# Rescheduling a hand-synchronised adaLN attention and MLP block: setup order, late waits for the second MLP weight, and earlier transposes and copies within each batch step

A Trainium2 kernel in raw Bass, reviewed for correctness before it was run.

## The reference

~~~python
import numpy as np
import jax
import jax.numpy as jnp
def _softmax(x, axis=-1):
    return jax.nn.softmax(x, axis=axis)
def _gelu(x):
    return jax.nn.gelu(x, approximate=True)
def _silu(x):
    return jax.nn.silu(x)
def _sigmoid(x):
    return jax.nn.sigmoid(x)
def _layernorm(x, axis=-1, eps=1e-05):
    m = jnp.mean(x, axis=axis, keepdims=True)
    v = jnp.var(x, axis=axis, keepdims=True)
    return (x - m) / jnp.sqrt(v + eps)
def _scatter_add(tgt, idx, src, axis=0):
    return tgt.at[idx].add(src)
def _segment_sum(src, seg, n):
    return jax.ops.segment_sum(src, seg, n)
kernel_name = 'mk_cond_seq_d1_seqx_r4_ce6ba9'
def setup_inputs(seed: int=0):
    np.random.seed(seed)
    _w = jnp.asarray
    def _rec_inputs():
        import jax
        import jax.numpy as jnp
        _rk = jax.random.key(seed)
        x = -0.000125 + 0.9999 * jax.random.normal(jax.random.fold_in(_rk, 1), (8, 256, 256), jnp.float32)
        _lenS = 256 - jax.random.randint(jax.random.fold_in(_rk, 7), (8,), 0, max(1, 256 // 4) + 1, jnp.int32)
        _lenS2 = 256 - jax.random.randint(jax.random.fold_in(_rk, 8), (8,), 0, max(1, 256 // 4) + 1, jnp.int32)
        cond_1024 = 0.000887014 + 1.03683 * jax.random.normal(jax.random.fold_in(_rk, 11), (8, 256), jnp.float32)
        return (x, cond_1024)
    x, cond_1024 = _rec_inputs()
    def _L0_cond_setup():
        import jax, jax.numpy as jnp
        import numpy as np
        EPS = 1e-06
        WINDOW = 256
        NUM_HEADS = 16
        def _layernorm(x):
            mu = jnp.mean(x, axis=-1, keepdims=True)
            var = jnp.mean(jnp.square(x - mu), axis=-1, keepdims=True)
            return (x - mu) * jax.lax.rsqrt(var + EPS)
        def _windowed_attn(h, w_qkv, b_qkv, w_proj, b_proj):
            B, T, C = h.shape
            H = NUM_HEADS
            d = C // H
            Nw = T // WINDOW
            qkv = h @ w_qkv + b_qkv
            qkv = qkv.reshape(B, Nw, WINDOW, 3, H, d)
            q, k, v = (qkv[..., 0, :, :], qkv[..., 1, :, :], qkv[..., 2, :, :])
            scores = jnp.einsum('bnihd,bnjhd->bnhij', q, k) * d ** (-0.5)
            attn = jax.nn.softmax(scores, axis=-1)
            out = jnp.einsum('bnhij,bnjhd->bnihd', attn, v).reshape(B, T, C)
            return out @ w_proj + b_proj
        key = jax.random.key(seed)
        ks = jax.random.split(key, 16)
        B, T, C = (2, 4096, 256)
        Dff = 4 * C
        s = lambda fan_in: 1.0 / np.sqrt(fan_in)
        inp = {'x': jax.random.normal(ks[0], (B, T, C), jnp.float32), 'c': jax.random.normal(ks[1], (B, C), jnp.float32), 'w_qkv': jax.random.normal(ks[2], (C, 3 * C), jnp.float32) * s(C), 'b_qkv': jnp.zeros((3 * C,), jnp.float32), 'w_proj': jax.random.normal(ks[3], (C, C), jnp.float32) * s(C), 'b_proj': jnp.zeros((C,), jnp.float32), 'w_ada': jax.random.normal(ks[4], (C, 6 * C), jnp.float32) * s(C), 'b_ada': jnp.zeros((6 * C,), jnp.float32), 'w1': jax.random.normal(ks[5], (C, Dff), jnp.float32) * s(C), 'b1': jnp.zeros((Dff,), jnp.float32), 'w2': jax.random.normal(ks[6], (Dff, C), jnp.float32) * s(Dff), 'b2': jnp.zeros((C,), jnp.float32)}
        return inp
    _L0_cond_all = _L0_cond_setup()
    _L0_cond_in = {k: v for k, v in _L0_cond_all.items() if k in ('w_qkv', 'b_qkv', 'w_proj', 'b_proj', 'w_ada', 'b_ada', 'w1', 'b1', 'w2', 'b2')}
    del _L0_cond_all
    return {'x': x, 'cond_1024': cond_1024, 'L0_cond_w_qkv': _L0_cond_in['w_qkv'], 'L0_cond_b_qkv': _L0_cond_in['b_qkv'], 'L0_cond_w_proj': _L0_cond_in['w_proj'], 'L0_cond_b_proj': _L0_cond_in['b_proj'], 'L0_cond_w_ada': _L0_cond_in['w_ada'], 'L0_cond_b_ada': _L0_cond_in['b_ada'], 'L0_cond_w1': _L0_cond_in['w1'], 'L0_cond_b1': _L0_cond_in['b1'], 'L0_cond_w2': _L0_cond_in['w2'], 'L0_cond_b2': _L0_cond_in['b2']}
def reference(x, cond_1024, L0_cond_w_qkv, L0_cond_b_qkv, L0_cond_w_proj, L0_cond_b_proj, L0_cond_w_ada, L0_cond_b_ada, L0_cond_w1, L0_cond_b1, L0_cond_w2, L0_cond_b2):
    import jax
    import jax.numpy as jnp
    def _L0_cond_ref(x, c, w_qkv, b_qkv, w_proj, b_proj, w_ada, b_ada, w1, b1, w2, b2):
        import jax, jax.numpy as jnp
        import numpy as np
        EPS = 1e-06
        WINDOW = 256
        NUM_HEADS = 16
        def _layernorm(x):
            mu = jnp.mean(x, axis=-1, keepdims=True)
            var = jnp.mean(jnp.square(x - mu), axis=-1, keepdims=True)
            return (x - mu) * jax.lax.rsqrt(var + EPS)
        def _windowed_attn(h, w_qkv, b_qkv, w_proj, b_proj):
            B, T, C = h.shape
            H = NUM_HEADS
            d = C // H
            Nw = T // WINDOW
            qkv = h @ w_qkv + b_qkv
            qkv = qkv.reshape(B, Nw, WINDOW, 3, H, d)
            q, k, v = (qkv[..., 0, :, :], qkv[..., 1, :, :], qkv[..., 2, :, :])
            scores = jnp.einsum('bnihd,bnjhd->bnhij', q, k) * d ** (-0.5)
            attn = jax.nn.softmax(scores, axis=-1)
            out = jnp.einsum('bnhij,bnjhd->bnihd', attn, v).reshape(B, T, C)
            return out @ w_proj + b_proj
        mod = jax.nn.silu(c) @ w_ada + b_ada
        C = x.shape[-1]
        shift_msa, scale_msa, gate_msa, shift_mlp, scale_mlp, gate_mlp = [mod[:, i * C:(i + 1) * C][:, None, :] for i in range(6)]
        h = _layernorm(x)
        h = h * (1.0 + scale_msa) + shift_msa
        h = _windowed_attn(h, w_qkv, b_qkv, w_proj, b_proj)
        x = x + h * gate_msa
        h = _layernorm(x)
        h = h * (1.0 + scale_mlp) + shift_mlp
        h = jax.nn.gelu(h @ w1 + b1, approximate=True) @ w2 + b2
        x = x + h * gate_mlp
        return x
    x = _L0_cond_ref(x, cond_1024, L0_cond_w_qkv, L0_cond_b_qkv, L0_cond_w_proj, L0_cond_b_proj, L0_cond_w_ada, L0_cond_b_ada, L0_cond_w1, L0_cond_b1, L0_cond_w2, L0_cond_b2)
    return x
_drawn_inputs = setup_inputs
def setup_inputs(seed=0):
    import zlib
    import numpy as np
    out = dict(_drawn_inputs(seed))
    spreads = {'L0_cond_b_qkv': (0.0, 0.1),
     'L0_cond_b_proj': (0.0, 0.1),
     'L0_cond_b_ada': (0.0, 0.1),
     'L0_cond_b1': (0.0, 0.1),
     'L0_cond_b2': (0.0, 0.1)}
    factors = {}
    for name, (base, spread) in spreads.items():
        noise = np.random.default_rng([zlib.crc32(name.encode()), seed]).standard_normal(out[name].shape)
        drawn = base * np.exp(spread * noise) if base else spread * noise
        out[name] = jnp.asarray(drawn.astype(out[name].dtype))
    for name, factor in factors.items():
        out[name] = (out[name] * factor).astype(out[name].dtype)
    return out
~~~

## The kernel before

This version passed the check below.

Parts that the change does not touch are left out, as marked.

~~~python
import concourse.bass as bass
from concourse import mybir
from contextlib import ExitStack
F32 = mybir.dt.float32
F32R = mybir.dt.float32r
ALU = mybir.AluOpType
ACT = mybir.ActivationFunctionType
AX = mybir.AxisListType
P = 128
EPS = 1e-6
ZROW = 48
TENSOR_STEPS = ["cond_T", "bias_T", "mod_T", "qkv_bias", "gate_rows", "proj_bias", "mlp_bias"]
SCALAR_STEPS = ["exp_cond", "wqkv_hi", "wp_hi", "w1_hi", "w2_hi"]
VECTOR_STEPS = ["plus_one", "recip", "silu", "bias_T", "mod_msa", "mod_mlp", "scale_msa", "scale_mlp",
                "wqkv_lo", "qkv_bias", "gate_rows", "proj_bias", "gate_proj_bias", "gate_mlp_bias",
                "wp_lo", "mlp_bias"]
POOL_STEPS = ["minus_half", "eps", "ident_zero", "ident", "v_zero0", "v_zero1", "v_one0", "v_one1", "q_stack0", "k_stack0",
              "q_stack1", "k_stack1", "zero_rows", "w1_lo", "w2_lo"]
def done(steps, name):
    return steps.index(name) + 1
def adaln_block_kernel(nc, x, cond, w_qkv, b_qkv, w_proj, b_proj, w_ada, b_ada, w1, b1, w2, b2, out):
    B, T, C = x.shape
    F = w1.shape[1]
    H = 16
    D = C // H
    SCALE = float(D) ** -0.5
    KC = C // P
    NT = T // P
    FT = F // P
    HG = 4
    NCH = (H // HG) * NT
    NMX = (H // 2) * NT
    NF1 = FT // 2
    assert D == 16 and KC == 2 and NT == 2 and B % 2 == 0 and B >= 6
    R_ADA, R_QKV, R_B1 = 0, 6 * KC, 9 * KC
    NROW = R_B1 + FT
    SHIFT1, SCALE1, SHIFT2, SCALE2 = 0, KC, 3 * KC, 4 * KC
    qk_scr = nc.dram_tensor("qk_scratch", [4, C, T], F32, kind="Internal").ap()
    gate_scr = nc.dram_tensor("gate_scratch", [B, 4 * C], F32, kind="Internal").ap()
    max_scr = nc.dram_tensor("max_scratch", [2, 2, H, T], F32, kind="Internal").ap()
    ctx = ExitStack()
    with ctx:
        def sb(name, shape, dt=F32):
            return ctx.enter_context(nc.sbuf_tensor(name, shape, dt))
        def sem(name):
            return ctx.enter_context(nc.semaphore(name))
# ... lines 47 to 112 left out
        ps = ctx.enter_context(nc.psum_tensor("ps", [P, 8, 512], F32))
        def halves(bank):
            return ps[:, bank, :].rearrange("p (a n) -> p a n", a=2)
        s_cond, s_bias, s_wada, s_wqkv, s_wp, s_rowb, s_w1, s_w2 = (
# ... lines 117 to 132 left out
        DX = 16
        N_STACK = 7 * DX
        N_SCR = 4 * DX
        x_b = x.rearrange("b (t p) c -> b p t c", p=P)
        out_b = out.rearrange("b (t p) c -> b p t c", p=P)
        HEAD_START = {
# ... lines 139 to 147 left out
        block = ctx.enter_context(nc.Block())
        def first(b):
            return isinstance(b, int) and b == 0
        def batches(engine, step):
# ... lines 152 to 159 left out
        def _(sp):
            head_start("sp", sp)
            def of(dram, b):
                return dram[b] if isinstance(b, int) else dram[bass.ds(b, 1)].rearrange("a p t c -> (a p) t c")
            def load_x(b):
                if not (isinstance(b, int) and b == 0):
                    sp.wait_ge(v_xn1, b * NT)
                sp.dma_start(x_in[:, :, :], of(x_b, b)).then_inc(s_xin, DX)
            def load_gates(b, n, s_g):
                gate_b = gate_scr[bass.ds(b, 1), :] if not isinstance(b, int) else gate_scr[b:b + 1, :]
                sp.dma_start(gates[:, 2 * n:2 * n + 2, :].rearrange("p s c -> p (s c)"),
                             gate_b[:, 2 * C * n:2 * C * (n + 1)].broadcast_to([P, 2 * C])).then_inc(s_g, DX)
            def store(b):
                sp.wait_ge(p_y, b * NT + (NT + NT))
                sp.dma_start(of(out_b, b), result[:, :, :]).then_inc(s_out, DX)
            def stack(b, par):
                if isinstance(b, int) and b == 0:
                    sp.wait_ge(p_set, done(POOL_STEPS, "k_stack0"))
                    sp.wait_ge(p_set, done(POOL_STEPS, "zero_rows"))
                    for r in range(2):
                        sp.dma_start(max_scr[1, r], zero_rows[:, :]).then_inc(s_zscr, DX)
                    sp.wait_ge(s_zscr, 2 * DX)
                elif isinstance(b, int) and b == 1:
                    sp.wait_ge(p_set, done(POOL_STEPS, "k_stack1"))
                if not (isinstance(b, int) and b == 0):
                    sp.wait_ge(s_stack, b * N_STACK)
                sp.wait_ge(a_qk, b * 4 + 4)
                sp.wait_ge(v_qk, b * 4 + 4)
                for n, t in enumerate((qk_hi, qk_lo)):
                    for m in range(2):
                        sp.dma_start(qk_scr[2 * m + n].rearrange("(k p) t -> p k t", p=P),
                                     t[:, KC * m:KC * (m + 1), :].bitcast(F32)).then_inc(s_qkscr, DX)
                if not (isinstance(b, int) and b < 2):
                    sp.wait_ge(t_st, (b - 1) * NCH)
                sp.dma_start(q_stack[par][ZROW:ZROW + 2, :, :].bitcast(F32), max_scr[1]).then_inc(s_stack, DX)
                sp.wait_ge(s_qkscr, b * N_SCR + N_SCR)
                for dst, pieces in ((q_stack[par], (0, 1, 0)), (k_stack[par], (2, 2, 3))):
                    for r, piece in enumerate(pieces):
                        sp.dma_start(dst[D * r:D * (r + 1), :, :].bitcast(F32),
                                     qk_scr[piece].rearrange("(h d) t -> d h t", d=D)).then_inc(s_stack, DX)
            def max_rows(b, par):
                sp.wait_ge(a_m, b + 1)
                sp.wait_ge(v_m, b + 1)
                for r, t in enumerate((m_hi, m_lo)):
                    sp.dma_start(max_scr[0, r], t[:, :].bitcast(F32)).then_inc(s_mscr, DX)
                sp.wait_ge(s_mscr, b * 2 * DX + 2 * DX)
                sp.dma_start(q_stack[par][ZROW:ZROW + 2, :, :].bitcast(F32), max_scr[0]).then_inc(s_mrow, DX)
            sp.dma_start(cond_sb, cond).then_inc(s_cond, DX)
            for r0, v in ((R_ADA, b_ada), (R_QKV, b_qkv), (R_B1, b1)):
                n = v.shape[0] // P
                sp.dma_start(bias_rows[r0:r0 + n, :], v.rearrange("(r p) -> r p", p=P)).then_inc(s_bias, DX)
            load_x(0)
            sp.dma_start(wada_raw, w_ada.rearrange("(k p) n -> p k n", p=P)).then_inc(s_wada, DX)
            sp.dma_start(wqkv_raw, w_qkv.rearrange("(k p) n -> p k n", p=P)).then_inc(s_wqkv, DX)
            sp.dma_start(wp_raw, w_proj.rearrange("(k p) n -> p k n", p=P)).then_inc(s_wp, DX)
            for n, v in enumerate((b_ada[2 * C:3 * C], b_ada[5 * C:6 * C], b_proj, b2)):
                sp.dma_start(row_bias[:, n, :], v.rearrange("(a c) -> a c", a=1).broadcast_to([B, C])
                             ).then_inc(s_rowb, DX)
            load_x(1)
            stack(0, 0)
            sp.wait_ge(t_set, done(TENSOR_STEPS, "gate_rows"))
            sp.dma_start(w1_raw, w1.rearrange("(k p) n -> p k n", p=P)).then_inc(s_w1, DX)
            stack(1, 1)
            sp.wait_ge(a_set, done(SCALAR_STEPS, "wqkv_hi"))
            sp.wait_ge(v_set, done(VECTOR_STEPS, "wqkv_lo"))
            sp.dma_start(w2_raw, w2.rearrange("(k p) n -> p k n", p=P)).then_inc(s_w2, DX)
            sp.wait_ge(v_set, done(VECTOR_STEPS, "gate_mlp_bias"))
            sp.dma_start(gate_scr, rows.rearrange("b s c -> b (s c)")).then_inc(s_gscr, DX)
            sp.wait_ge(s_gscr, DX)
            max_rows(0, 0)
            def step(b, par, ahead):
                if ahead == 2:
                    load_x(b + 2)
# ... lines 233 to 235 left out
                if ahead == 2:
                    stack(b + 2, par)
                if ahead >= 1:
                    max_rows(b + 1, 1 - par)
# ... lines 240 to 246 left out
        def _(pe):
            head_start("pe", pe)
            def three(out_ap, a_hi, a_lo, b_hi, b_lo, first, last):
                pe.matmul(out_ap, a_hi, b_hi, start=first, stop=False)
                pe.matmul(out_ap, a_hi, b_lo, start=False, stop=False)
# ... lines 252 to 268 left out
            def v_tiles(b):
# ... lines 270 to 275 left out
                last.then_inc(t_v, 1)
            def max_scores(b, par, s):
                t, hp = s // (H // 2), s % (H // 2)
                if s == 0:
# ... lines 280 to 286 left out
                last.then_inc(t_smax, 1)
            def max_T(b):
                pe.wait_ge(v_max, b * NMX + NMX)
                for t in range(NT):
                    last = pe.transpose(ps[0:H, 5, P * t:P * (t + 1)], neg_max[:, t, :], ident[:, :])
                last.then_inc(t_m, 1)
            def scores(b, par, c):
                g, t = c // NT, c % NT
                if c >= 2:
                    pe.wait_ge(a_exp, b * NCH + (c - 1))
                for u in range(HG):
                    h = HG * g + u
                    last = pe.matmul(halves(2 * (c % 2) + u // 2)[:, u % 2, :],
                                     k_stack[par][:, h, P * t:P * (t + 1)], q_stack[par][:, h, :],
                                     start=True, stop=True)
                last.then_inc(t_st, 1)
            def p_v(b, par, c):
                g, t = c // NT, c % NT
                pe.wait_ge(a_exp, b * NCH + (c + 1))
                for u in range(HG):
                    last = pe.matmul(halves(6 + g // 2)[32 * u:32 * (u + 1), g % 2, :],
                                     v_ext[par][:, t, HG * g + u, :],
                                     probs[:, c % 4, T * u:T * (u + 1)],
                                     start=(t == 0), stop=(t == NT - 1))
                last.then_inc(t_pv, 1)
            def mlp_out(b):
                for f in range(FT):
                    if f % 2 == 0:
                        pe.wait_ge(v_ghi, b * NF1 + (NF1 + f // 2 + 1))
                        pe.wait_ge(p_glo, b * NF1 + (NF1 + f // 2 + 1))
                    for t in range(NT):
                        tt = slice(P * t, P * (t + 1))
                        last = three(ps[:, (6, 4)[t], 0:C], g_hi[:, f, tt], g_lo[:, f, tt],
                                     w2_hi[:, f, :], w2_lo[:, f, :], f == 0, f == FT - 1)
                        if f == FT - 1:
                            last.then_inc(t_f2, 1)
            pe.wait_ge(p_set, done(POOL_STEPS, "ident"))
            pe.wait_ge(s_cond, DX)
            for k in range(KC):
                last = pe.transpose(ps[:, 7, B * k:B * (k + 1)], cond_sb[:, P * k:P * (k + 1)], ident[0:B, 0:B])
            last.then_inc(t_set, 1)
            pe.wait_ge(s_bias, 3 * DX)
            pe.transpose(ps[:, 6, 0:NROW], bias_rows, ident[0:NROW, 0:NROW]).then_inc(t_set, 1)
            pe.wait_ge(v_set, done(VECTOR_STEPS, "silu"))
            pe.wait_ge(s_wada, DX)
            for m in (*range(SHIFT1, SCALE1 + KC), *range(SHIFT2, SCALE2 + KC)):
# ... lines 333 to 336 left out
            norm_T(0)
            pe.wait_ge(v_set, done(VECTOR_STEPS, "mod_msa"))
            pe.wait_ge(s_wqkv, DX)
            for m in range(3 * KC):
# ... lines 341 to 343 left out
            last.then_inc(t_set, 1)
            pe.wait_ge(a_set, done(SCALAR_STEPS, "wqkv_hi"))
            pe.wait_ge(v_set, done(VECTOR_STEPS, "wqkv_lo"))
            qk_tiles(0, 0, 1)
            qk_tiles(0, 1, 0)
# ... lines 349 to 360 left out
            v_tiles(1)
            pe.wait_ge(v_set, done(VECTOR_STEPS, "qkv_bias"))
            pe.wait_ge(s_wp, DX)
            for k in range(KC):
                last = pe.matmul(ps[0:B, 6, 0:C], qkv_bias[:, 2 * KC + k, :], wp_raw[:, k, :],
                                 start=(k == 0), stop=(k == KC - 1))
            last.then_inc(t_set, 1)
            pe.wait_ge(v_set, done(VECTOR_STEPS, "gate_rows"))
            for s in range(NMX):
                max_scores(0, 0, s)
            pe.wait_ge(s_w1, DX)
            for m in range(FT):
                for k in range(KC):
                    last = pe.matmul(ps[:, 7, B * m:B * (m + 1)], w1_raw[:, k, P * m:P * (m + 1)],
                                     mod_T[:, SHIFT2 + k, :], start=(k == 0), stop=(k == KC - 1))
            last.then_inc(t_set, 1)
            max_T(0)
            pe.wait_ge(a_qk, 8)
            pe.wait_ge(v_qk, 8)
            pe.wait_ge(a_set, done(SCALAR_STEPS, "w2_hi"))
            pe.wait_ge(p_set, done(POOL_STEPS, "w2_lo"))
            pe.wait_ge(v_set, done(VECTOR_STEPS, "mlp_bias"))
            pe.wait_ge(a_m, 1)
            pe.wait_ge(v_m, 1)
            def step(b, par, ahead):
                pe.wait_ge(s_mrow, b * DX + DX)
                pe.wait_ge(a_gelu, b * FT + FT)
                pe.wait_ge(a_v, b + 2 if ahead else b + 1)
                for c in range(NCH):
                    scores(b, par, c)
                    if ahead:
                        max_scores(b + 1, 1 - par, 2 * c)
                        max_scores(b + 1, 1 - par, 2 * c + 1)
                    if c:
                        p_v(b, par, c - 1)
                p_v(b, par, NCH - 1)
                if ahead == 2:
                    norm_T(b + 2)
                pe.wait_ge(a_oraw, b + 1)
                pe.wait_ge(v_oraw, b + 1)
                for t in range(NT):
                    for g in range(H // HG):
                        last = pe.transpose(ps[:, 2 + t, P * g:P * (g + 1)], o_raw[:, g, P * t:P * (t + 1)],
                                            ident[:, :])
                last.then_inc(t_ot, 1)
                if ahead == 2:
                    qk_tiles(b + 2, 0, 1)
                pe.wait_ge(v_otok, b + 1)
                for k in range(KC):
                    for t in range(NT):
                        last = pe.transpose(halves(6)[:, k, P * t:P * (t + 1)], o_tok[:, t, P * k:P * (k + 1)],
                                            ident[:, :])
                last.then_inc(t_ot2, 1)
                if ahead == 2:
# ... lines 415 to 417 left out
                for t in range(NT):
                    for k in range(KC):
                        tt = slice(P * t, P * (t + 1))
                        last = three(halves(7)[:, t, :], oT_hi[:, k, tt], oT_lo[:, k, tt],
                                     wp_hi[:, k, :], wp_lo[:, k, :], k == 0, k == KC - 1)
                last.then_inc(t_proj, 1)
                if ahead == 2:
                    v_tiles(b + 2)
                if ahead:
                    max_T(b + 1)
                if not first(b):
                    mlp_out(b - 1)
                pe.wait_ge(v_xn2, b * NT + NT)
                for k in range(KC):
                    for t in range(NT):
                        last = pe.transpose(halves(3)[:, k, P * t:P * (t + 1)], xn[:, t, P * k:P * (k + 1)],
                                            ident[:, :])
                last.then_inc(t_h2, 1)
                if ahead == 2:
                    pe.wait_ge(a_qk, b * 4 + 12)
                    pe.wait_ge(v_qk, b * 4 + 12)
                if ahead:
                    pe.wait_ge(a_m, b + 2)
                    pe.wait_ge(v_m, b + 2)
                pe.wait_ge(v_y, b * NT + NT)
                pe.wait_ge(a_h2, b * KC + KC)
                pe.wait_ge(v_h2, b * KC + KC)
                for f in range(FT):
                    for k in range(KC):
                        ff = slice(P * f, P * (f + 1))
                        last = three(halves((0, 1, 4, 5)[f // 2])[:, f % 2, :], w1_hi[:, k, ff],
                                     w1_lo[:, k, ff], h2_hi[:, k, :], h2_lo[:, k, :], k == 0, k == KC - 1)
                    if f % 2:
                        last.then_inc(t_f1, 1)
            batches(pe, step)
            pe.wait_ge(a_gelu, B * FT + 6)
            mlp_out(B - 1)
        @block.scalar
        def _(act):
            head_start("act", act)
            def of(b):
                return bass.ds(b, 1) if not isinstance(b, int) else slice(b, b + 1)
            def h1_part(b):
                act.wait_ge(t_h1, b + 1)
                if not (isinstance(b, int) and b == 0):
                    act.wait_ge(t_v, b)
                for k in range(KC):
                    act.activation(h1_hi[:, k, :], halves(0)[:, k, :], ACT.Copy,
                                   scale=mod_T[:, SCALE1 + k, of(b)]).then_inc(a_h1, 1)
            def qk_part(b, m):
# ... lines 468 to 470 left out
                for j in range(KC):
                    act.activation(qk_hi[:, KC * m + j, :], halves(1 - m)[:, j, :], ACT.Identity,
                                   bias=qkv_bias[:, KC * m + j, of(b)]).then_inc(a_qk, 1)
            def v_part(b, par):
                act.wait_ge(t_v, b + 1)
                act.activation(v_ext[par][:, :, :, 0:D],
                               halves(2).rearrange("p t (h d) -> p t h d", d=D), ACT.Copy).then_inc(a_v, 1)
            def m_part(b):
                act.wait_ge(t_m, b + 1)
                if not (isinstance(b, int) and b == 0):
                    act.wait_ge(s_mscr, b * 2 * DX)
                act.activation(m_hi[:, :], ps[0:H, 5, 0:T], ACT.Copy).then_inc(a_m, 1)
            act.wait_ge(t_set, done(TENSOR_STEPS, "cond_T"))
            act.activation(exp_c[:, :, :], ps[:, 7, 0:KC * B].rearrange("p (k b) -> p k b", k=KC), ACT.Exp,
                           scale=-1.0).then_inc(a_set, 1)
            act.wait_ge(s_wqkv, DX)
            act.activation(wqkv_hi[:, :, :], wqkv_raw, ACT.Copy).then_inc(a_set, 1)
            act.wait_ge(v_set, done(VECTOR_STEPS, "scale_msa"))
            h1_part(0)
            act.wait_ge(v_set, done(VECTOR_STEPS, "qkv_bias"))
            qk_part(0, 0)
            qk_part(0, 1)
            act.wait_ge(p_set, done(POOL_STEPS, "v_one1"))
            v_part(0, 0)
            h1_part(1)
            qk_part(1, 0)
            qk_part(1, 1)
            v_part(1, 1)
            act.wait_ge(s_wp, DX)
            act.activation(wp_hi[:, :, :], wp_raw, ACT.Copy).then_inc(a_set, 1)
            act.wait_ge(s_w1, DX)
            act.activation(w1_hi[:, :, :], w1_raw, ACT.Copy).then_inc(a_set, 1)
            act.wait_ge(s_w2, DX)
            act.activation(w2_hi[:, :, :], w2_raw, ACT.Copy).then_inc(a_set, 1)
            m_part(0)
            act.wait_ge(v_set, done(VECTOR_STEPS, "mlp_bias"))
            act.wait_ge(p_set, done(POOL_STEPS, "w2_lo"))
            act.wait_ge(t_set, done(TENSOR_STEPS, "mlp_bias"))
            def step(b, par, ahead):
                for c in range(NCH):
                    act.wait_ge(t_st, b * NCH + (c + 1))
                    if c >= 4:
                        act.wait_ge(t_pv, b * NCH + (c - 3))
                    act.activation(probs[:, c % 4, :], ps[:, 2 * (c % 2):2 * (c % 2) + 2, :]
                                   .rearrange("p a n -> p (a n)"), ACT.Exp, scale=SCALE).then_inc(a_exp, 1)
                act.wait_ge(t_pv, b * NCH + NCH // 2)
                act.wait_ge(t_ot, b + 1)
                act.activation(o_raw[:, 0:2, :], halves(6), ACT.Copy).then_inc(a_oraw, 1)
                if ahead == 2:
                    h1_part(b + 2)
                    qk_part(b + 2, 0)
                act.wait_ge(t_ot2, b + 2)
                act.wait_ge(t_proj, b + 1)
                act.activation(oT_hi[:, :, :], halves(6), ACT.Copy).then_inc(a_oT, 1)
                if ahead == 2:
                    qk_part(b + 2, 1)
                    v_part(b + 2, par)
                if ahead:
                    m_part(b + 1)
                act.wait_ge(t_h2, b + 2)
                act.wait_ge(t_f1, b * NF1 + NF1)
                for k in range(KC):
                    act.activation(h2_hi[:, k, :], halves(3)[:, k, :], ACT.Copy,
                                   scale=mod_T[:, SCALE2 + k, of(b)]).then_inc(a_h2, 1)
                act.wait_ge(v_ghi, b * NF1 + NF1)
                act.wait_ge(p_glo, b * NF1 + NF1)
                for f in range(FT):
                    if f % 2 == 0:
                        act.wait_ge(t_f1, b * NF1 + (NF1 + f // 2 + 1))
                    act.activation(gelu[:, f, :], halves((0, 1, 4, 5)[f // 2])[:, f % 2, :],
                                   ACT.Gelu_apprx_tanh, bias=mlp_bias[:, f, of(b)]).then_inc(a_gelu, 1)
            batches(act, step)
        @block.vector
        def _(dve):
            head_start("dve", dve)
            def of(b):
                return bass.ds(b, 1) if not isinstance(b, int) else slice(b, b + 1)
            def norm_stats(src, b, stats, mv, s_bn, s_mv, between):
                for t in range(NT):
                    dve.bn_stats(stats[:, t, :], src[:, t, :]).then_inc(s_bn, 1)
                dve.wait_ge(s_bn, b * NT + NT)
                between()
                for t in range(NT):
                    dve.bn_aggr(mv[:, t, :], stats[:, t, :]).then_inc(s_mv, 1)
            def norm_apply(src, b, mv, rstd, dst, s_rstd, s_xn):
                dve.wait_ge(s_rstd, b + 1)
                for t in range(NT):
                    dve.tensor_scalar(dst[:, t, :], src[:, t, :], mv[:, t, 0:1], rstd[:, t:t + 1],
                                      ALU.subtract, ALU.mult).then_inc(s_xn, 1)
            def norm1_stats(b, between=lambda: None):
                dve.wait_ge(s_xin, b * DX + DX)
                norm_stats(x_in, b, stats1, mv1, v_bn1, v_mv1, between)
# ... lines 563 to 583 left out
            def reduce_max(b, s):
# ... lines 585 to 588 left out
                dve.tensor_reduce(neg_max[:, t, 2 * hp:2 * hp + 2], halves(4 + s % 2), AX.X, ALU.max,
                                  negate=True).then_inc(v_max, 1)
            def m_part(b):
                dve.wait_ge(a_m, b + 1)
                if not (isinstance(b, int) and b == 0):
# ... lines 594 to 596 left out
            def wide(ap2, n):
                return ap2.unsqueeze(2).broadcast_to([ap2.shape[0], ap2.shape[1], n])
            dve.wait_ge(a_set, done(SCALAR_STEPS, "exp_cond"))
            dve.tensor_scalar(exp_c[:, :, :], exp_c[:, :, :], 1.0, None, ALU.add).then_inc(v_set, 1)
            dve.wait_ge(v_set, done(VECTOR_STEPS, "plus_one"))
            dve.reciprocal(cond_T[:, :, :], exp_c[:, :, :]).then_inc(v_set, 1)
            dve.wait_ge(v_set, done(VECTOR_STEPS, "recip"))
            dve.tensor_tensor(silu_T[:, :, :], ps[:, 7, 0:KC * B].rearrange("p (k b) -> p k b", k=KC),
                              cond_T[:, :, :], ALU.mult).then_inc(v_set, 1)
# ... lines 606 to 608 left out
            norm1_apply(0)
            dve.wait_ge(v_set, done(VECTOR_STEPS, "bias_T"))
            dve.wait_ge(t_set, done(TENSOR_STEPS, "mod_T"))
            for m0 in (SHIFT1, SHIFT2):
                dve.tensor_tensor(mod_T[:, m0:m0 + 2 * KC, :],
                                  ps[:, 4, B * m0:B * (m0 + 2 * KC)].rearrange("p (m b) -> p m b", b=B),
                                  wide(bias_T[:, m0:m0 + 2 * KC], B), ALU.add).then_inc(v_set, 1)
            dve.wait_ge(v_set, done(VECTOR_STEPS, "mod_mlp"))
            for m0 in (SCALE1, SCALE2):
                dve.tensor_scalar(mod_T[:, m0:m0 + KC, :], mod_T[:, m0:m0 + KC, :], 1.0, None, ALU.add
                                  ).then_inc(v_set, 1)
            dve.wait_ge(a_set, done(SCALAR_STEPS, "wqkv_hi"))
            dve.tensor_tensor(wqkv_lo[:, :, :], wqkv_raw, wqkv_hi[:, :, :].bitcast(F32), ALU.subtract
                              ).then_inc(v_set, 1)
            dve.wait_ge(v_set, done(VECTOR_STEPS, "scale_msa"))
            h1_part(0)
            dve.wait_ge(t_set, done(TENSOR_STEPS, "qkv_bias"))
# ... lines 626 to 628 left out
            norm1_apply(1)
            dve.wait_ge(v_set, done(VECTOR_STEPS, "qkv_bias"))
            qk_part(0, 0)
            qk_part(0, 1)
# ... lines 633 to 636 left out
            dve.wait_ge(t_set, done(TENSOR_STEPS, "gate_rows"))
            dve.tensor_tensor(rows[:, 0:3:2, :], halves(5)[0:B], row_bias[:, 0:2, :], ALU.add
                              ).then_inc(v_set, 1)
            dve.wait_ge(t_set, done(TENSOR_STEPS, "proj_bias"))
            dve.tensor_tensor(rows[:, 1, :], ps[0:B, 6, 0:C], row_bias[:, 2, :], ALU.add
                              ).then_inc(v_set, 1)
            dve.wait_ge(v_set, done(VECTOR_STEPS, "proj_bias"))
            dve.tensor_tensor(rows[:, 1, :], rows[:, 1, :], rows[:, 0, :], ALU.mult).then_inc(v_set, 1)
            dve.tensor_tensor(rows[:, 3, :], row_bias[:, 3, :], rows[:, 2, :], ALU.mult).then_inc(v_set, 1)
            dve.wait_ge(a_set, done(SCALAR_STEPS, "wp_hi"))
            dve.tensor_tensor(wp_lo[:, :, :], wp_raw, wp_hi[:, :, :].bitcast(F32), ALU.subtract
                              ).then_inc(v_set, 1)
            for s in range(NMX):
                reduce_max(0, s)
            dve.wait_ge(t_set, done(TENSOR_STEPS, "mlp_bias"))
            dve.tensor_tensor(mlp_bias[:, :, :], ps[:, 7, 0:FT * B].rearrange("p (m b) -> p m b", b=B),
                              wide(bias_T[:, R_B1:R_B1 + FT], B), ALU.add).then_inc(v_set, 1)
            m_part(0)
            dve.wait_ge(s_gscr, DX)
            def gate(n):
                return gates[:, n:n + 1, :].broadcast_to([P, NT, C])
            def mlp_gate(b):
                dve.wait_ge(s_gmlp, b * DX + DX)
                dve.wait_ge(s_out, b * DX + DX)
                for t in range(NT):
                    dve.wait_ge(t_f2, b * NT + (NT + t + 1))
                    dve.tensor_tensor(result[:, t, :], ps[:, (6, 4)[t], 0:C], gates[:, 2, :], ALU.mult
                                      ).then_inc(v_y, 1)
            def step(b, par, ahead):
                if ahead:
                    for s in range(NMX):
                        if ahead == 2 and s == NMX // 2:
                            norm1_stats(b + 2, lambda: reduce_max(b + 1, s))
                        else:
                            reduce_max(b + 1, s)
                        if ahead == 2 and s == NMX // 2 + 2:
                            norm1_apply(b + 2)
                dve.wait_ge(t_pv, b * NCH + NCH)
                dve.wait_ge(t_ot, b + 1)
                dve.tensor_copy(o_raw[:, 2:4, :], halves(7)).then_inc(v_oraw, 1)
                if ahead == 2:
                    h1_part(b + 2)
                dve.wait_ge(t_ot, b + 2)
                o_ps = ps[:, 2:4, :].rearrange("p t (h e) -> p (t h) e", e=32)
                dve.reciprocal(den_rec[:, :], o_ps[:, :, D]).then_inc(v_rec, 1)
# ... lines 682 to 688 left out
                dve.wait_ge(t_proj, b + 1)
                dve.tensor_tensor(oT_lo[:, :, :], halves(6), oT_hi[:, :, :].bitcast(F32), ALU.subtract
                                  ).then_inc(v_oT, 1)
                if ahead == 2:
# ... lines 693 to 695 left out
                dve.wait_ge(p_x2g, b + 1)
                dve.tensor_tensor(x2[:, :, :], halves(7), gate(0), ALU.mult).then_inc(v_prod, 1)
                dve.wait_ge(v_prod, b + 1)
                dve.wait_ge(p_xres, b + 1)
                dve.tensor_tensor(x2[:, :, :], x2[:, :, :], x_res[:, :, :], ALU.add).then_inc(v_x2, 1)
                dve.wait_ge(v_x2, b + 2)
                norm_stats(x2, b, stats2, mv2, v_bn2, v_mv2, (lambda: m_part(b + 1)) if ahead else lambda: None)
                dve.wait_ge(t_h2, b + 1)
                norm_apply(x2, b, mv2, rstd2, xn, p_rstd2, v_xn2)
                if not first(b):
                    mlp_gate(b - 1)
                dve.wait_ge(a_h2, b * KC + KC)
                for k in range(KC):
                    dve.scalar_tensor_tensor(h2_lo[:, k, :], halves(3)[:, k, :], mod_T[:, SCALE2 + k, of(b)],
                                             h2_hi[:, k, :].bitcast(F32), ALU.mult, ALU.subtract
                                             ).then_inc(v_h2, 1)
                dve.wait_ge(t_f2, b * NT + NT)
                for j in range(NF1):
                    dve.wait_ge(a_gelu, b * FT + (FT + 2 * j + 2))
                    dve.tensor_copy(g_hi[:, 2 * j:2 * j + 2, :], gelu[:, 2 * j:2 * j + 2, :]).then_inc(v_ghi, 1)
            batches(dve, step)
            mlp_gate(B - 1)
        @block.gpsimd
        def _(pool):
            head_start("pool", pool)
            def rstd_of(b, mv, ve, rstd, s_mv, s_ve, s_rstd):
                pool.wait_ge(s_mv, b * NT + NT)
                pool.tensor_tensor(ve[:, :], mv[:, :, 1], eps[:, :], ALU.add).then_inc(s_ve, 1)
                pool.wait_ge(s_ve, b + 1)
                pool.tensor_tensor(rstd[:, :], ve[:, :], minus_half[:, :], ALU.pow).then_inc(s_rstd, 1)
            def final_sum(b):
                pool.wait_ge(p_x2g, b + 2)
                for t in range(NT):
                    pool.wait_ge(v_y, b * NT + (NT + t + 1))
                    pool.tensor_tensor(result[:, t, :], result[:, t, :], x2g[:, t, :], ALU.add).then_inc(p_y, 1)
            def rstd1_of(b):
                rstd_of(b, mv1, ve1, rstd1, v_mv1, p_ve1, p_rstd1)
            pool.memset(minus_half[:, :], -0.5).then_inc(p_set, 1)
            pool.memset(eps[:, :], EPS).then_inc(p_set, 1)
            pool.memset(ident[:, :], 0.0).then_inc(p_set, 1)
            pool.wait_ge(p_set, done(POOL_STEPS, "ident_zero"))
            pool.affine_select(out=ident[:, :], in_=ident[:, :], compare_op=ALU.not_equal, fill=1.0, base=0,
                               pattern=[[-1, P]], channel_multiplier=1).then_inc(p_set, 1)
            rstd1_of(0)
            for i in range(2):
                pool.memset(v_ext[i][:, :, :, D:32], 0.0).then_inc(p_set, 1)
            pool.wait_ge(p_set, done(POOL_STEPS, "v_zero1"))
            for i in range(2):
                pool.memset(v_ext[i][:, :, :, D:D + 1], 1.0).then_inc(p_set, 1)
            for i in range(2):
                pool.memset(q_stack[i][:, :, :].bitcast(F32), 0.0).then_inc(p_set, 1)
                pool.memset(k_stack[i][:, :, :].bitcast(F32), 1.0).then_inc(p_set, 1)
                if i == 0:
                    rstd1_of(1)
            pool.memset(zero_rows[:, :], 0.0).then_inc(p_set, 1)
            pool.wait_ge(a_set, done(SCALAR_STEPS, "w1_hi"))
            pool.tensor_tensor(w1_lo[:, :, :], w1_raw, w1_hi[:, :, :].bitcast(F32), ALU.subtract
                               ).then_inc(p_set, 1)
            pool.wait_ge(a_set, done(SCALAR_STEPS, "w2_hi"))
            pool.tensor_tensor(w2_lo[:, :, :], w2_raw, w2_hi[:, :, :].bitcast(F32), ALU.subtract
                               ).then_inc(p_set, 1)
            def step(b, par, ahead):
                pool.wait_ge(s_gmsa, b * DX + DX)
                pool.wait_ge(s_xres, b * DX + DX)
                pool.tensor_tensor(x_res[:, :, :], x_res[:, :, :], gates[:, 1:2, :].broadcast_to([P, NT, C]),
                                   ALU.add).then_inc(p_xres, 1)
                if ahead == 2:
                    rstd1_of(b + 2)
                rstd_of(b, mv2, ve2, rstd2, v_mv2, p_ve2, p_rstd2)
                if not first(b):
                    final_sum(b - 1)
                pool.wait_ge(p_y, b * NT + NT)
# ... lines 768 to 779 left out
_INS = ['x', 'cond_1024', 'L0_cond_w_qkv', 'L0_cond_b_qkv', 'L0_cond_w_proj', 'L0_cond_b_proj',
        'L0_cond_w_ada', 'L0_cond_b_ada', 'L0_cond_w1', 'L0_cond_b1', 'L0_cond_w2', 'L0_cond_b2']
def kernel(**inputs):
# ... lines 783 to 788 left out
    for name in _INS:
        a = _np.ascontiguousarray(inputs[name])
        arrays[f"in_{name}_dram"] = a
        args.append(nc.dram_tensor(f"in_{name}_dram", a.shape, _mybir.dt.from_np(a.dtype), kind="ExternalInput").ap())
    shape = inputs['x'].shape
    args.append(nc.dram_tensor("out_0_dram", shape, _mybir.dt.from_np(_np.dtype('float32')), kind="ExternalOutput").ap())
# ... lines 795 to 798 left out
~~~

## The change

The change shortens stalls on the critical path of the five engines without altering any arithmetic. In setup, the zero rows are made and staged in DRAM sooner, batch 0's row-max transpose and split come before other preparation, and the wait for the split of `w2` is put off until it is needed. In each step, `norm_T(b + 2)` and the first `o_raw` copy fill time around the last attention chunk. The second layer norm's transposes go inside the previous batch's `mlp_out`, and `mlp_gate` follows the `h2_lo` split, so that the first four `f1` tiles need not wait for it.

~~~diff
--- before.py
+++ after.py
@@ -13,10 +13,10 @@
 SCALAR_STEPS = ["exp_cond", "wqkv_hi", "wp_hi", "w1_hi", "w2_hi"]
 VECTOR_STEPS = ["plus_one", "recip", "silu", "bias_T", "mod_msa", "mod_mlp", "scale_msa", "scale_mlp",
                 "wqkv_lo", "qkv_bias", "gate_rows", "proj_bias", "gate_proj_bias", "gate_mlp_bias",
                 "wp_lo", "mlp_bias"]
-POOL_STEPS = ["minus_half", "eps", "ident_zero", "ident", "v_zero0", "v_zero1", "v_one0", "v_one1", "q_stack0", "k_stack0",
-              "q_stack1", "k_stack1", "zero_rows", "w1_lo", "w2_lo"]
+POOL_STEPS = ["minus_half", "eps", "ident_zero", "ident", "zero_rows", "v_zero0", "v_zero1", "v_one0", "v_one1", "q_stack0", "k_stack0",
+              "q_stack1", "k_stack1", "w1_lo", "w2_lo"]
 def done(steps, name):
     return steps.index(name) + 1
 def adaln_block_kernel(nc, x, cond, w_qkv, b_qkv, w_proj, b_proj, w_ada, b_ada, w1, b1, w2, b2, out):
     B, T, C = x.shape
@@ -174,11 +174,8 @@
                 sp.dma_start(of(out_b, b), result[:, :, :]).then_inc(s_out, DX)
             def stack(b, par):
                 if isinstance(b, int) and b == 0:
                     sp.wait_ge(p_set, done(POOL_STEPS, "k_stack0"))
-                    sp.wait_ge(p_set, done(POOL_STEPS, "zero_rows"))
-                    for r in range(2):
-                        sp.dma_start(max_scr[1, r], zero_rows[:, :]).then_inc(s_zscr, DX)
                     sp.wait_ge(s_zscr, 2 * DX)
                 elif isinstance(b, int) and b == 1:
                     sp.wait_ge(p_set, done(POOL_STEPS, "k_stack1"))
                 if not (isinstance(b, int) and b == 0):
@@ -214,8 +211,11 @@
             sp.dma_start(wp_raw, w_proj.rearrange("(k p) n -> p k n", p=P)).then_inc(s_wp, DX)
             for n, v in enumerate((b_ada[2 * C:3 * C], b_ada[5 * C:6 * C], b_proj, b2)):
                 sp.dma_start(row_bias[:, n, :], v.rearrange("(a c) -> a c", a=1).broadcast_to([B, C])
                              ).then_inc(s_rowb, DX)
+            sp.wait_ge(p_set, done(POOL_STEPS, "zero_rows"))
+            for r in range(2):
+                sp.dma_start(max_scr[1, r], zero_rows[:, :]).then_inc(s_zscr, DX)
             load_x(1)
             stack(0, 0)
             sp.wait_ge(t_set, done(TENSOR_STEPS, "gate_rows"))
             sp.dma_start(w1_raw, w1.rearrange("(k p) n -> p k n", p=P)).then_inc(s_w1, DX)
@@ -308,10 +308,12 @@
                                      v_ext[par][:, t, HG * g + u, :],
                                      probs[:, c % 4, T * u:T * (u + 1)],
                                      start=(t == 0), stop=(t == NT - 1))
                 last.then_inc(t_pv, 1)
-            def mlp_out(b):
+            def mlp_out(b, between=lambda: None):
                 for f in range(FT):
+                    if f == FT - 2:
+                        between()
                     if f % 2 == 0:
                         pe.wait_ge(v_ghi, b * NF1 + (NF1 + f // 2 + 1))
                         pe.wait_ge(p_glo, b * NF1 + (NF1 + f // 2 + 1))
                     for t in range(NT):
@@ -367,19 +369,20 @@
             last.then_inc(t_set, 1)
             pe.wait_ge(v_set, done(VECTOR_STEPS, "gate_rows"))
             for s in range(NMX):
                 max_scores(0, 0, s)
+            max_T(0)
             pe.wait_ge(s_w1, DX)
             for m in range(FT):
                 for k in range(KC):
                     last = pe.matmul(ps[:, 7, B * m:B * (m + 1)], w1_raw[:, k, P * m:P * (m + 1)],
                                      mod_T[:, SHIFT2 + k, :], start=(k == 0), stop=(k == KC - 1))
             last.then_inc(t_set, 1)
-            max_T(0)
             pe.wait_ge(a_qk, 8)
             pe.wait_ge(v_qk, 8)
-            pe.wait_ge(a_set, done(SCALAR_STEPS, "w2_hi"))
-            pe.wait_ge(p_set, done(POOL_STEPS, "w2_lo"))
+            pe.wait_ge(a_set, done(SCALAR_STEPS, "w1_hi"))
+            pe.wait_ge(v_set, done(VECTOR_STEPS, "wp_lo"))
+            pe.wait_ge(p_set, done(POOL_STEPS, "w1_lo"))
             pe.wait_ge(v_set, done(VECTOR_STEPS, "mlp_bias"))
             pe.wait_ge(a_m, 1)
             pe.wait_ge(v_m, 1)
             def step(b, par, ahead):
@@ -392,11 +395,11 @@
                         max_scores(b + 1, 1 - par, 2 * c)
                         max_scores(b + 1, 1 - par, 2 * c + 1)
                     if c:
                         p_v(b, par, c - 1)
+                if ahead == 2:
+                    norm_T(b + 2)
                 p_v(b, par, NCH - 1)
-                if ahead == 2:
-                    norm_T(b + 2)
                 pe.wait_ge(a_oraw, b + 1)
                 pe.wait_ge(v_oraw, b + 1)
                 for t in range(NT):
                     for g in range(H // HG):
@@ -424,26 +427,32 @@
                 if ahead == 2:
                     v_tiles(b + 2)
                 if ahead:
                     max_T(b + 1)
-                if not first(b):
-                    mlp_out(b - 1)
-                pe.wait_ge(v_xn2, b * NT + NT)
-                for k in range(KC):
-                    for t in range(NT):
-                        last = pe.transpose(halves(3)[:, k, P * t:P * (t + 1)], xn[:, t, P * k:P * (k + 1)],
-                                            ident[:, :])
-                last.then_inc(t_h2, 1)
+                def norm2_T():
+                    pe.wait_ge(v_xn2, b * NT + NT)
+                    for k in range(KC):
+                        for t in range(NT):
+                            last = pe.transpose(halves(3)[:, k, P * t:P * (t + 1)],
+                                                xn[:, t, P * k:P * (k + 1)], ident[:, :])
+                    last.then_inc(t_h2, 1)
+                if first(b):
+                    norm2_T()
+                    pe.wait_ge(a_set, done(SCALAR_STEPS, "w2_hi"))
+                    pe.wait_ge(p_set, done(POOL_STEPS, "w2_lo"))
+                else:
+                    mlp_out(b - 1, norm2_T)
                 if ahead == 2:
                     pe.wait_ge(a_qk, b * 4 + 12)
                     pe.wait_ge(v_qk, b * 4 + 12)
                 if ahead:
                     pe.wait_ge(a_m, b + 2)
                     pe.wait_ge(v_m, b + 2)
-                pe.wait_ge(v_y, b * NT + NT)
                 pe.wait_ge(a_h2, b * KC + KC)
                 pe.wait_ge(v_h2, b * KC + KC)
                 for f in range(FT):
+                    if f == 4:
+                        pe.wait_ge(v_y, b * NT + NT)
                     for k in range(KC):
                         ff = slice(P * f, P * (f + 1))
                         last = three(halves((0, 1, 4, 5)[f // 2])[:, f % 2, :], w1_hi[:, k, ff],
                                      w1_lo[:, k, ff], h2_hi[:, k, :], h2_lo[:, k, :], k == 0, k == KC - 1)
@@ -499,24 +508,25 @@
             act.wait_ge(s_wp, DX)
             act.activation(wp_hi[:, :, :], wp_raw, ACT.Copy).then_inc(a_set, 1)
             act.wait_ge(s_w1, DX)
             act.activation(w1_hi[:, :, :], w1_raw, ACT.Copy).then_inc(a_set, 1)
+            m_part(0)
             act.wait_ge(s_w2, DX)
             act.activation(w2_hi[:, :, :], w2_raw, ACT.Copy).then_inc(a_set, 1)
-            m_part(0)
             act.wait_ge(v_set, done(VECTOR_STEPS, "mlp_bias"))
-            act.wait_ge(p_set, done(POOL_STEPS, "w2_lo"))
+            act.wait_ge(p_set, done(POOL_STEPS, "w1_lo"))
             act.wait_ge(t_set, done(TENSOR_STEPS, "mlp_bias"))
             def step(b, par, ahead):
                 for c in range(NCH):
+                    if c == NCH - 1:
+                        act.wait_ge(t_pv, b * NCH + NCH // 2)
+                        act.wait_ge(t_ot, b + 1)
+                        act.activation(o_raw[:, 0:2, :], halves(6), ACT.Copy).then_inc(a_oraw, 1)
                     act.wait_ge(t_st, b * NCH + (c + 1))
                     if c >= 4:
                         act.wait_ge(t_pv, b * NCH + (c - 3))
                     act.activation(probs[:, c % 4, :], ps[:, 2 * (c % 2):2 * (c % 2) + 2, :]
                                    .rearrange("p a n -> p (a n)"), ACT.Exp, scale=SCALE).then_inc(a_exp, 1)
-                act.wait_ge(t_pv, b * NCH + NCH // 2)
-                act.wait_ge(t_ot, b + 1)
-                act.activation(o_raw[:, 0:2, :], halves(6), ACT.Copy).then_inc(a_oraw, 1)
                 if ahead == 2:
                     h1_part(b + 2)
                     qk_part(b + 2, 0)
                 act.wait_ge(t_ot2, b + 2)
@@ -531,8 +541,10 @@
                 act.wait_ge(t_f1, b * NF1 + NF1)
                 for k in range(KC):
                     act.activation(h2_hi[:, k, :], halves(3)[:, k, :], ACT.Copy,
                                    scale=mod_T[:, SCALE2 + k, of(b)]).then_inc(a_h2, 1)
+                if first(b):
+                    act.wait_ge(p_set, done(POOL_STEPS, "w2_lo"))
                 act.wait_ge(v_ghi, b * NF1 + NF1)
                 act.wait_ge(p_glo, b * NF1 + NF1)
                 for f in range(FT):
                     if f % 2 == 0:
@@ -647,12 +659,12 @@
             dve.tensor_tensor(wp_lo[:, :, :], wp_raw, wp_hi[:, :, :].bitcast(F32), ALU.subtract
                               ).then_inc(v_set, 1)
             for s in range(NMX):
                 reduce_max(0, s)
+            m_part(0)
             dve.wait_ge(t_set, done(TENSOR_STEPS, "mlp_bias"))
             dve.tensor_tensor(mlp_bias[:, :, :], ps[:, 7, 0:FT * B].rearrange("p (m b) -> p m b", b=B),
                               wide(bias_T[:, R_B1:R_B1 + FT], B), ALU.add).then_inc(v_set, 1)
-            m_part(0)
             dve.wait_ge(s_gscr, DX)
             def gate(n):
                 return gates[:, n:n + 1, :].broadcast_to([P, NT, C])
             def mlp_gate(b):
@@ -701,15 +713,15 @@
                 dve.wait_ge(v_x2, b + 2)
                 norm_stats(x2, b, stats2, mv2, v_bn2, v_mv2, (lambda: m_part(b + 1)) if ahead else lambda: None)
                 dve.wait_ge(t_h2, b + 1)
                 norm_apply(x2, b, mv2, rstd2, xn, p_rstd2, v_xn2)
-                if not first(b):
-                    mlp_gate(b - 1)
                 dve.wait_ge(a_h2, b * KC + KC)
                 for k in range(KC):
                     dve.scalar_tensor_tensor(h2_lo[:, k, :], halves(3)[:, k, :], mod_T[:, SCALE2 + k, of(b)],
                                              h2_hi[:, k, :].bitcast(F32), ALU.mult, ALU.subtract
                                              ).then_inc(v_h2, 1)
+                if not first(b):
+                    mlp_gate(b - 1)
                 dve.wait_ge(t_f2, b * NT + NT)
                 for j in range(NF1):
                     dve.wait_ge(a_gelu, b * FT + (FT + 2 * j + 2))
                     dve.tensor_copy(g_hi[:, 2 * j:2 * j + 2, :], gelu[:, 2 * j:2 * j + 2, :]).then_inc(v_ghi, 1)
@@ -735,8 +747,9 @@
             pool.memset(ident[:, :], 0.0).then_inc(p_set, 1)
             pool.wait_ge(p_set, done(POOL_STEPS, "ident_zero"))
             pool.affine_select(out=ident[:, :], in_=ident[:, :], compare_op=ALU.not_equal, fill=1.0, base=0,
                                pattern=[[-1, P]], channel_multiplier=1).then_inc(p_set, 1)
+            pool.memset(zero_rows[:, :], 0.0).then_inc(p_set, 1)
             rstd1_of(0)
             for i in range(2):
                 pool.memset(v_ext[i][:, :, :, D:32], 0.0).then_inc(p_set, 1)
             pool.wait_ge(p_set, done(POOL_STEPS, "v_zero1"))
@@ -744,11 +757,9 @@
                 pool.memset(v_ext[i][:, :, :, D:D + 1], 1.0).then_inc(p_set, 1)
             for i in range(2):
                 pool.memset(q_stack[i][:, :, :].bitcast(F32), 0.0).then_inc(p_set, 1)
                 pool.memset(k_stack[i][:, :, :].bitcast(F32), 1.0).then_inc(p_set, 1)
-                if i == 0:
-                    rstd1_of(1)
-            pool.memset(zero_rows[:, :], 0.0).then_inc(p_set, 1)
+            rstd1_of(1)
             pool.wait_ge(a_set, done(SCALAR_STEPS, "w1_hi"))
             pool.tensor_tensor(w1_lo[:, :, :], w1_raw, w1_hi[:, :, :].bitcast(F32), ALU.subtract
                                ).then_inc(p_set, 1)
             pool.wait_ge(a_set, done(SCALAR_STEPS, "w2_hi"))
~~~

## The check

The check is the build for the chip, then a run in the instruction-level simulator with its race detector on. The run must end, and the outputs must be finite and agree with the reference within bounds. The ways it can end:

A. it passes
B. a data race: two accesses to the same memory (SBUF, PSUM or DRAM) that nothing orders, a PSUM bank conflict among them
C. a semaphore race: a wait that different increments can meet, or an increment or clear that is not ordered with a wait and can change what the wait sees
D. deadlock or hang: instructions wait on each other for ever, whether the build finds the cycle, the simulator stops, or the run times out
E. NaN or inf turns up in an output or on the way
F. wrong values: finite, but they differ from the reference by more than the check allows
G. a read of memory that was never written or still holds another tile's data, or an access out of bounds
H. the build refuses the kernel: no space, an operand or instruction that the hardware rules do not allow, or a check of the builder such as low-precision accumulation
I. the chip stops the program with an error

## The review, before the run

Constants: NCH=8, NMX=16, NF1=4, FT=8, NT=KC=2. Waits such as `b * NT + NT` at b=0 rely on the unchanged head-start increments.

**Bank 0, `norm_T(b + 2)` before `p_v(7)`.** Even chunks use banks 0 and 1, odd chunks 2 and 3. Chunk 6 is the last reader of bank 0. `p_v(6)`, issued just before, waits `a_exp >= b*8 + 7`, so exp 6 has finished. Exp 7 reads banks 2 and 3. The open `p_v` group is in bank 7, so the transposes cannot disturb it. `norm1_apply(b + 2)` precedes the DVE's `t_pv` wait, so there is no cycle.

**Bank 6, early `o_raw`.** Chunks 0 to 3 write bank 6 and chunks 4 to 7 write bank 7. `t_pv >= b*8 + 4` therefore covers every bank 6 write. PE reaches `p_v(3)` after `scores(4)`, which needs only three exps. The copy is free to overwrite `o_raw` by `t_ot >= b + 1`.

**Bank 3, `norm2_T` inside `mlp_out(b - 1)`.** The open sums are in banks 6 and 4, while the transposes write bank 3, whose readers finished by `v_otok`. The wait on `v_xn2` needs `p_rstd2`. Pool produces it before `final_sum(b - 1)`, and DVE no longer has `mlp_gate` before `h2_lo`. The chain `v_xn2`, `t_h2`, `a_h2`, `v_h2`, `mlp_gate`, `v_y` is acyclic. `mlp_out` f=6,7 needs only `v_ghi` and `p_glo` from the previous step.

**Banks 4 and 6, late `v_y`.** f=0..3 write banks 0 and 1. f=4 is the first write to bank 4, and `if f == 4` waits `v_y >= b*2 + 2` there, with both `mlp_gate(b - 1)` reads done. Bank 6 is next written by the next step's `p_v`, also after that wait. Bank 5 is protected by the `a_m` and `v_m` waits.

**Other `mlp_gate` dependencies.** `s_gmlp` and `s_out` for b-1 come from the previous SP step. Later gate loads and stores still follow `v_y` and `p_y`. Nothing that produces `h2` waits on them.

**Setup counts.** `POOL_STEPS` matches the new emission order: `zero_rows` 5, `k_stack0` 11, `k_stack1` 13, `w1_lo` 14, `w2_lo` 15. The two zero DMAs give `s_zscr` 32, and `stack(0, 0)` waits 32 before reading `max_scr[1]`. `stack(0, 0)` no longer waits for the second stack's memsets. It touches only the first pair, and `stack(1, 1)` waits 13. `rstd1_of(1)` still precedes anything that blocks Pool on ACT.

**`max_T(0)` and `m_part(0)`.** PE transposes after `v_max >= 16`. ACT copies after `w1_hi`, then DVE subtracts, then DVE waits for PE's `mlp_bias`. All three engines were reordered consistently. `t_m`, `a_m` and `v_m` are separate from the `*_set` counters, so no step number shifts.

**Place of least trust: the relaxed `w2_lo` gate.** PE now enters step 0 after `w1_hi`, `wp_lo` and `w1_lo`, which covers `wp` and `w1`. It waits `w2_hi` and `w2_lo` at the end of step 0's `norm2_T`, before its first `mlp_out` in step 1. The raw weights look like views of step buffers, and their declarations are omitted. `w1_raw` waits on PE's use of `wada_raw`, and `w2_raw` waits on `wqkv_raw`. A `[P, 8, 256]` `w2_raw` fits `gelu` exactly. ACT still waits `w1_lo` and PE's `mlp_bias` before `probs`, and now waits `w2_lo` before the first `gelu` write. If the view lay in `g_hi` instead, `g_hi` follows `a_gelu` and is ordered too. Only placement in `probs` or an attention buffer would race. `wada_raw` and `wqkv_raw` together need 4608 floats per partition against 4096 in `probs`, so that is unlikely.

**Numerics and shapes.** No operand, scale, dtype or accumulation order changes, and `start`/`stop` flags are untouched.

Chances: A 89, B 5, C 1, D 3, E 0.5, F 0.5, G 0.5, H 0.5, I 0.

Forecast: A.

## The result

The version passed the check.

## Which parts matter

Each of these was run through the same check:

- the change without its part at lines 17 to 218 (from `POOL_STEPS = ["minus_half", "eps", "ident_zero", "ident", "v_zero0", "`) of the kernel before: failed with a data race ("RaceCondition: Single-core race (core 0) / WRITE(v_ext1) without proper synchronization with prior op WRITE(v_ext1) which is Pool instruction #14, but this WRITE is only synchronized with Pool instructions through #13. / Prior Instruction I-4084 :  PL Memset out=[dt.float32@v_ext1_set+16:[[1024, 128], [32, 32], [1, 16]]] mode=Const constant=0  update:S[p_set]++1")
- the change without its part at lines 396 to 446 (from `p_v(b, par, NCH - 1)`) of the kernel before: passed the check
- the change without its part at lines 503 to 518 (from `act.wait_ge(s_w2, DX)`) of the kernel before: passed the check

## Why

The decisive run is the one that kept the old step list, and with it SP's old place for the zero-row DMAs. Pool now issues `zero_rows` fifth, so `v_zero1` is increment 7 of `p_set`. The old list gives `done(POOL_STEPS, "v_zero1")` as 6. Pool's wait then passes with the zero memset of `v_ext[1]` possibly in flight, and the memset of column `D:D + 1` overlaps it. The tool reported a race between two writes of `v_ext1`. In the passing version the list is moved with the memset: `zero_rows` 5, `v_zero1` 7, `k_stack0` 11, `k_stack1` 13, `w1_lo` 14, `w2_lo` 15, matching emission.

Because SP's zero-row DMAs move ahead of `load_x(1)`, Pool's memset has to move ahead as well. SP now waits for `zero_rows` ahead of `load_x(1)`. Pool issues that memset ahead of `rstd1_of(0)` and `rstd1_of(1)`. `rstd1_of(1)` waits `v_mv1` at 4, whose producers need `s_xin` at 32, hence `load_x(1)`. With the memset left behind `rstd1_of(1)`, SP would wait for Pool and Pool, through DVE, for SP (not run).

**The `w2` gate.** PE's waits for `w2_hi` and `w2_lo` were in neither place in the run without lines 396 to 446: the setup waits stayed removed and the late ones were taken out. It passed. Among the waits that are left is `act.wait_ge(p_set, done(POOL_STEPS, "w2_lo"))` before batch 0's first `gelu`. PE's `pe.wait_ge(a_gelu, b * FT + FT)` then needs 16 at step 1, so step 0's gelus are done before the first `mlp_out`. The late PE waits are thus spare for correctness. Dropping the ACT wait as well is not run.

**Norm transposes inside `mlp_out`.** The open sums are in banks 6 and 4 and the transposes write bank 3. The Trainium skill's "PSUM — Partial Sum Buffer" page limits what a group start clears to its own bank and quadrants, so the sums survive. `between()` waits `v_xn2`, and DVE's `norm_apply` stands ahead of `mlp_gate(b - 1)`. Were `mlp_gate` ahead of `norm_apply`, PE would wait at f=6 for `v_xn2` while DVE waited for `t_f2` from f=7 (not run).

**Late `v_y`.** f=0 to 3 write banks 0 and 1. f=4 is the first write to bank 4, which `mlp_gate` reads for t=1, and the wait stands there. Put at f=6, it would leave that read unordered with the matmuls of f=4 and 5 (not run).

**Early `norm_T`.** Chunk 6 is the last user of bank 0, where `h1_part` reads. `p_v(6)` has already waited `a_exp` at `b * NCH + 7`, and the open group is in bank 7.

**Early `o_raw`.** Before exp 7, ACT waits `t_pv` only for four chunks, all that write bank 6. Waiting for eight would hang: `p_v(7)` itself waits for exp 7 (not run). Restoring ACT's old order at lines 503 to 518 passed, so the new order is not needed for correctness.

The evidence does not settle what the left-out lines hold, such as the head-start values and where the raw weights lie. It shows no gain in speed. The DVE moves and the `f == 4` wait were not removed alone.

## On a chip

No chip run is shown. The Trainium skill's "PSUM — Partial Sum Buffer" page says the chip does not arbitrate two engines on one bank and quadrant, so the late `v_y` wait and the early `norm_T` and `o_raw` must hold under real timing. Whether the new order is faster there rests on nothing shown.

## The review in hindsight

The forecast was right. The deciding step was recounting the setup: "`POOL_STEPS` matches the new emission order: `zero_rows` 5, `k_stack0` 11, `k_stack1` 13, `w1_lo` 14, `w2_lo` 15." The run with the old list shows that a mismatch there fails, though the review put its least trust in the `w2_lo` gate. There it rightly noted PE's late wait before the first `mlp_out`, but did not say that the order holds without it. The run without lines 396 to 446 passed with no such PE wait, and `a_gelu` shows why.

One real gap is in the zero rows. The review checked their counts and `s_zscr`, but not that SP now waits for `zero_rows` ahead of `load_x(1)`, on which Pool's `rstd1_of(1)` depends. The new place of the memset, ahead of both `rstd1_of` calls of the setup, rules out that cycle, and the review could have said so from the diff.

## What to carry to other kernels

Where waits are numbered from a list of steps, recount every entry against the engine's emission order whenever one instruction moves. A move on one side alone makes the number wrong for every step from the old place to the new one, and in the run with the old list it made an unrelated pair of writes race. When a wait is moved ahead of a load, follow what its producer waits for, in case that chain comes back to the load. Before calling a moved wait essential, look for another semaphore that already carries the same order; here a run without PE's late waits passed.
